# A change to a kernel

A Trainium2 kernel in raw Bass. Each change is traced through the code before it is run; then its result is given, and at the end why.

## The inputs

From the reference program:

~~~python
kernel_name = 'mk_lm_tower_d1_tok_ids1024_r4_de65ca'
~~~

The reference program's inputs, by name, type and shape:

~~~text
x: int32 [128, 128]
L0_tok_weight: float32 [32000, 256]
L0_attn_W_qkv: float32 [256, 768]
L0_attn_qn_w: float32 [256]
L0_attn_kn_w: float32 [256]
L0_attn_W_out: float32 [256, 256]
L0_attn_b_out: float32 [256]
L0_ffn_w_gate: int32 [768, 256]
L0_ffn_w_up: int32 [768, 256]
L0_ffn_w_down: int32 [256, 768]
~~~

## The kernel

This version passes the check below.

~~~python
from contextlib import ExitStack
import concourse.bass as bass
from concourse import mybir
ALU = mybir.AluOpType
ACT = mybir.ActivationFunctionType
F32 = mybir.dt.float32
F16 = mybir.dt.float16
BF16 = mybir.dt.bfloat16
I32 = mybir.dt.int32
U32 = mybir.dt.uint32
AX_X = mybir.AxisListType.X
P = 128
TILES = 2
BLOCK = 32
HEAD = 16
W_SCALE = 256.0
MAX_VAL = 448.0
MIN_POW = 2.0 ** -6
TO_ULP = 1.5 * 2.0 ** 20
EXPONENT = 0x7F800000
INT8 = 127.0
EPS_LN = 1e-5
EPS_RMS = 1e-6
EPS_DEN = 1e-6
class Group:
    def __init__(self, pair, offset):
        self.pair, self.offset = pair, offset
    def plus(self, n):
        return Group(self.pair, self.offset + n)
    @property
    def slot(self):
        return self.offset % 2
    def past(self, n):
        return not isinstance(self.pair, int) or self.offset >= n
    def count(self, per, done=0):
        return self.pair * (2 * per) + (self.offset * per + done)
    def slot_count(self, per, done=0):
        return self.pair * per + (self.offset // 2 * per + done)
def lm_tower(nc, tokens, table, w_qkv, qn_w, kn_w, norm_cols, w_out, b_out, w_gate, w_up, w_down, out):
    N, B = tokens.shape
    VOCAB, D = table.shape
    HID = w_gate.shape[1]
    NG = B // TILES
    C = D // P
    J = HID // P
    NB = TILES * D // BLOCK
    HC = P // HEAD
    TOK = TILES * P
    KVW = P + HC
    assert N == P and D == 256 and TILES == 2 and B % TILES == 0 and HID % P == 0
    ctx = ExitStack()
    with ctx:
        def sb(name, shape, dt):
            return ctx.enter_context(nc.sbuf_tensor(name, shape, dt))
        def ps(name, shape):
            return ctx.enter_context(nc.psum_tensor(name, shape, F32))
        def sem(name):
            return ctx.enter_context(nc.semaphore(name))
        idx_all = sb("idx_all", [P, B], I32)
        wqkv_f = sb("wqkv_f", [P, C, 3 * D], F32)
        wqkv_h = sb("wqkv_h", [P, C, 3 * D], F16)
        wqkv_l = sb("wqkv_l", [P, C, 3 * D], F16)
        wout_f = sb("wout_f", [P, C, D], F32)
        wout_h = sb("wout_h", [P, C, D], F16)
        wout_l = sb("wout_l", [P, C, D], F16)
        gate_i = sb("gate_i", [P, C, HID], I32)
        up_i = sb("up_i", [P, C, HID], I32)
        down_i = sb("down_i", [P, J, D], I32)
        gate_w = sb("gate_w", [P, C, HID], F16)
        up_w = sb("up_w", [P, C, HID], F16)
        down_w = sb("down_w", [P, J, D], F16)
        norm_row = sb("norm_row", [P, 2, D], F32)
        sign_row = sb("sign_row", [P, 2, D], F32)
        norm_col = sb("norm_col", [P, 2, C], F32)
        norm_abs = sb("norm_abs", [P, C], F32)
        norm_neg = sb("norm_neg", [P, C], F32)
        bias_row = sb("bias_row", [P, D], F32)
        ident = sb("ident", [P, P], F32)
        ones_col = sb("ones_col", [P, 1], F32)
        heads = sb("heads", [P, HC, HEAD], F32)
        kv_mask = sb("kv_mask", [P, C, P], F32)
        sum_mask = sb("sum_mask", [P, C, HC], F32)
        minus_half = sb("minus_half", [P, TILES], F32)
        plus_half = sb("plus_half", [P, TILES], F32)
        eps_ln = sb("eps_ln", [P, TILES], F32)
        eps_k = sb("eps_k", [P, TILES], F32)
        idx_now = sb("idx_now", [P, 2, TILES], I32)
        raw = sb("raw", [P, 2, TILES * D], F32)
        amax = sb("amax", [P, NB], F32)
        scale = sb("scale", [P, NB], F32)
        inv_scale = sb("inv_scale", [P, NB], F32)
        xs = sb("xs", [P, TILES * D], F32)
        pow2 = sb("pow2", [P, TILES * D], F32)
        magic = sb("magic", [P, TILES * D], F32)
        shifted = sb("shifted", [P, TILES * D], F32)
        grid = sb("grid", [P, TILES * D], F32)
        h0 = sb("h0", [P, 2, TILES * D], F32)
        stats1 = sb("stats1", [P, TILES, 6], F32)
        mv1 = sb("mv1", [P, TILES, 2], F32)
        var1 = sb("var1", [P, TILES], F32)
        rstd1 = sb("rstd1", [P, TILES], F32)
        xn = sb("xn", [P, TILES * D], F32)
        x_h = sb("x_h", [P, C, TOK], F16)
        x_l = sb("x_l", [P, C, TOK], F16)
        sq_junk = sb("sq_junk", [P, TILES, D], F32)
        k_ssq = sb("k_ssq", [P, TILES], F32)
        k_var = sb("k_var", [P, TILES], F32)
        k_relu = sb("k_relu", [P, TILES, D], F32)
        v_aug = sb("v_aug", [P, TILES, C, P + 1], F32)
        q_relu = sb("q_relu", [P, C, TOK], F32)
        q_sq = sb("q_sq", [P, C, TOK], F32)
        q_sum = sb("q_sum", [P, TOK], F32)
        q_var = sb("q_var", [P, TILES], F32)
        q_eps = sb("q_eps", [P, TILES], F32)
        kv = sb("kv", [P, TILES, C, KVW], F32)
        den = sb("den", [P, TILES, C, HC], F32)
        rec = sb("rec", [P, TILES, C, HC], F32)
        on = sb("on", [P, TILES, D], F32)
        o_h = sb("o_h", [P, C, TOK], F16)
        o_l = sb("o_l", [P, C, TOK], F16)
        h1 = sb("h1", [P, 2, TILES * D], F32)
        stats2 = sb("stats2", [P, TILES, 6], F32)
        mv2 = sb("mv2", [P, TILES, 2], F32)
        var2 = sb("var2", [P, TILES], F32)
        rstd2 = sb("rstd2", [P, TILES], F32)
        yn = sb("yn", [P, TILES * D], F32)
        y_h = sb("y_h", [P, C, TOK], F16)
        y_l = sb("y_l", [P, C, TOK], F16)
        sg = sb("sg", [P, 2, TOK], F32)
        hid = sb("hid", [P, 2, TOK], F32)
        hid_h = sb("hid_h", [P, J, TOK], F16)
        hid_l = sb("hid_l", [P, J, TOK], F16)
        result = sb("result", [P, 2, TILES * D], F32)
        ps_t = ps("ps_t", [P, C, TOK])
        ps_k = [ps(f"ps_k{t}", [P, 2 * D]) for t in range(TILES)]
        ps_q = ps("ps_q", [P, 2 * D])
        ps_s = ps("ps_s", [P, 2 * D])
        ps_g = [ps(f"ps_g{b}", [P, 2, TOK]) for b in range(2)]
        ps_d = ps("ps_d", [P, TILES, D])
        ps_kv = [ps_s, ps_k[0]]
        ps_o = [ps_s, ps_k[1]]
        small_landed = sem("small_landed")
        wqkv_landed = sem("wqkv_landed")
        wout_landed = sem("wout_landed")
        ffn_landed = sem("ffn_landed")
        idx_landed = sem("idx_landed")
        set_pool = sem("set_pool")
        set_dve = sem("set_dve")
        attn_ready = sem("attn_ready")
        ffn_w_ready = sem("ffn_w_ready")
        idx_staged = sem("idx_staged")
        rows_landed = [[sem(f"rows_landed_{s}{t}") for t in range(TILES)] for s in range(2)]
        amax_done = sem("amax_done")
        scale_done = sem("scale_done")
        inv_done = sem("inv_done")
        xs_done = sem("xs_done")
        pow2_done = sem("pow2_done")
        magic_done = sem("magic_done")
        shifted_done = sem("shifted_done")
        grid_done = sem("grid_done")
        h0_done = sem("h0_done")
        stats1_done = sem("stats1_done")
        mv1_done = sem("mv1_done")
        var1_done = sem("var1_done")
        rstd1_done = sem("rstd1_done")
        bias_done = sem("bias_done")
        xn_done = sem("xn_done")
        xt_done = sem("xt_done")
        xh_done = sem("xh_done")
        xl_done = sem("xl_done")
        kvp_done = sem("kvp_done")
        q_done = sem("q_done")
        ssq_done = sem("ssq_done")
        kr_done = sem("kr_done")
        kvar_done = sem("kvar_done")
        beta_done = sem("beta_done")
        v_done = sem("v_done")
        qr_done = sem("qr_done")
        qsq_done = sem("qsq_done")
        qsum_done = sem("qsum_done")
        qss_done = sem("qss_done")
        qvar_done = sem("qvar_done")
        qeps_done = sem("qeps_done")
        kvps_done = sem("kvps_done")
        kv_done = sem("kv_done")
        o_done = sem("o_done")
        den_done = sem("den_done")
        rec_done = sem("rec_done")
        on_done = sem("on_done")
        ot_done = sem("ot_done")
        oh_done = sem("oh_done")
        ol_done = sem("ol_done")
        proj_done = sem("proj_done")
        h1_done = sem("h1_done")
        stats2_done = sem("stats2_done")
        mv2_done = sem("mv2_done")
        var2_done = sem("var2_done")
        rstd2_done = sem("rstd2_done")
        yn_done = sem("yn_done")
        yt_done = sem("yt_done")
        yh_done = sem("yh_done")
        yl_done = sem("yl_done")
        gu_done = sem("gu_done")
        sg_done = sem("sg_done")
        hid_done = sem("hid_done")
        hh_done = sem("hh_done")
        hl_done = sem("hl_done")
        down_done = sem("down_done")
        res_done = sem("res_done")
        stored = [sem(f"stored_{s}") for s in range(2)]
        out_v = out.rearrange("(g t p) d -> g p t d", t=TILES, p=P)
        blocks = lambda ap: ap.rearrange("p (b e) -> p b e", e=BLOCK)
        def spread(ap):
            return ap.unsqueeze(2).to_broadcast([P, NB, BLOCK])
        FIRST_LOOP, LAST_LOOP = 3, NG - 4
        PAIRS = (LAST_LOOP - FIRST_LOOP + 1) // 2
        def run(eng, step):
            for g in range(-3, FIRST_LOOP):
                step(Group(0, g), True, g + 2 >= 0, g + 1 >= 0, g >= 0, g >= 1)
            with eng.Fori(0, PAIRS) as pair:
                for o in range(2):
                    step(Group(pair, FIRST_LOOP + o), True, True, True, True, True)
            for g in range(FIRST_LOOP + 2 * PAIRS, NG + 1):
                step(Group(0, g), g + 3 < NG, g + 2 < NG, g + 1 < NG, g < NG, True)
        block = ctx.enter_context(nc.Block())
        @block.sync
        def _(sp):
            sp.dma_start(idx_all[:, :], tokens).then_inc(idx_landed, 16)
            sp.dma_start(norm_row[:, 0, :], qn_w.partition_broadcast(P)).then_inc(small_landed, 16)
            sp.dma_start(norm_row[:, 1, :], kn_w.partition_broadcast(P)).then_inc(small_landed, 16)
            sp.dma_start(norm_col[:, :, :], norm_cols).then_inc(small_landed, 16)
            sp.dma_start(bias_row[:, :], b_out.partition_broadcast(P)).then_inc(small_landed, 16)
            sp.dma_start(wqkv_f[:, :, :], w_qkv.rearrange("(c p) n -> p c n", p=P)).then_inc(wqkv_landed, 16)
            sp.dma_start(wout_f[:, :, :], w_out.rearrange("(c p) n -> p c n", p=P)).then_inc(wout_landed, 16)
            sp.dma_start(gate_i[:, :, :], w_gate.rearrange("(c p) n -> p c n", p=P)).then_inc(ffn_landed, 16)
            sp.dma_start(up_i[:, :, :], w_up.rearrange("(c p) n -> p c n", p=P)).then_inc(ffn_landed, 16)
            sp.dma_start(down_i[:, :, :], w_down.rearrange("(j p) n -> p j n", p=P)).then_inc(ffn_landed, 16)
            def step(g, load, quant, attn, ffn, tail):
                if tail:
                    f = g.plus(-1)
                    sp.wait_ge(res_done, f.count(1, 1))
                    row = f.count(1)
                    src = result[:, f.slot, :].rearrange("p (t d) -> p t d", t=TILES)
                    if isinstance(row, int):
                        dst = out_v[row]
                    else:
                        dst = out_v[bass.ds(row, 1)].rearrange("g p t d -> (g p) t d")
                    sp.dma_start(dst, src).then_inc(stored[f.slot], 16)
            run(sp, step)
            for s in range(2):
                sp.wait_ge(stored[s], 16 * (NG // 2))
        @block.gpsimd
        def _(pool):
            pool.memset(ident[:, :], 0.0).then_inc(set_pool, 1)
            pool.memset(heads[:, :, :], 1.0).then_inc(set_pool, 1)
            pool.memset(ones_col[:, :], 1.0).then_inc(set_pool, 1)
            pool.memset(minus_half[:, :], -0.5).then_inc(set_pool, 1)
            pool.memset(plus_half[:, :], 0.5).then_inc(set_pool, 1)
            pool.memset(eps_ln[:, :], EPS_LN).then_inc(set_pool, 1)
            pool.memset(eps_k[:, :], EPS_RMS * W_SCALE ** 2).then_inc(set_pool, 1)
            pool.wait_ge(set_pool, 7)
            pool.affine_select(out=ident[:, :], in_=ident[:, :], compare_op=ALU.not_equal, fill=1.0,
                               base=0, pattern=[[-1, P]], channel_multiplier=1).then_inc(set_pool, 1)
            pool.affine_select(out=heads[:, :, :], in_=heads[:, :, :], compare_op=ALU.is_ge, fill=0.0,
                               base=0, pattern=[[-HEAD, HC], [0, HEAD]], channel_multiplier=1).then_inc(set_pool, 1)
            pool.wait_ge(set_pool, 9)
            pool.affine_select(out=heads[:, :, :], in_=heads[:, :, :], compare_op=ALU.is_ge, fill=0.0,
                               base=HEAD - 1, pattern=[[HEAD, HC], [0, HEAD]], channel_multiplier=-1).then_inc(set_pool, 1)
            pool.wait_ge(idx_landed, 16)
            def step(g, load, quant, attn, ffn, tail):
                n, q, a, f = g.plus(3), g.plus(2), g.plus(1), g
                def low_part(j):
                    pool.wait_ge(hh_done, f.count(J, j + 1))
                    pool.tensor_tensor(hid_l[:, j, :], hid[:, j % 2, :], hid_h[:, j, :],
                                       ALU.subtract).then_inc(hl_done, 1)
                if load:
                    cols = n.count(TILES)
                    if isinstance(cols, int):
                        src = idx_all[:, cols:cols + TILES]
                    else:
                        src = idx_all[:, bass.ds(cols, TILES)]
                    for t in range(TILES):
                        if n.past(2):
                            pool.wait_ge(rows_landed[n.slot][t], n.slot_count(16))
                    pool.tensor_copy(idx_now[:, n.slot, :], src).then_inc(idx_staged, 1)
                if ffn:
                    pool.wait_ge(mv2_done, f.count(TILES, TILES))
                    pool.tensor_tensor(var2[:, :], mv2[:, :, 1], eps_ln[:, :], ALU.add).then_inc(var2_done, 1)
                    pool.wait_ge(var2_done, f.count(1, 1))
                    if f.past(1):
                        pool.wait_ge(yn_done, f.count(TILES))
                    pool.tensor_tensor(rstd2[:, :], var2[:, :], minus_half[:, :], ALU.pow).then_inc(rstd2_done, 1)
                if load:
                    pool.wait_ge(idx_staged, n.count(1, 1))
                    if n.past(2):
                        pool.wait_ge(xs_done, n.count(1, -1))
                if quant:
                    pool.wait_ge(inv_done, q.count(1, 1))
                    if q.past(1):
                        pool.wait_ge(pow2_done, q.count(1))
                        pool.wait_ge(shifted_done, q.count(1))
                    pool.tensor_tensor(blocks(xs[:, :]), blocks(raw[:, q.slot, :]), spread(inv_scale[:, :]),
                                       ALU.mult).then_inc(xs_done, 1)
                if attn:
                    pool.wait_ge(ssq_done, a.count(TILES, TILES))
                    pool.tensor_tensor(k_var[:, :], k_ssq[:, :], eps_k[:, :], ALU.add).then_inc(kvar_done, 1)
                    pool.wait_ge(kvar_done, a.count(1, 1))
                    if a.past(1):
                        pool.wait_ge(kvps_done, a.count(TILES))
                    pool.tensor_tensor(v_aug[:, :, :, P], k_var[:, :].unsqueeze(2).to_broadcast([P, TILES, C]),
                                       minus_half[:, 0:1].unsqueeze(2).to_broadcast([P, TILES, C]),
                                       ALU.pow).then_inc(beta_done, 1)
                if load:
                    for t in range(TILES):
                        pool.indirect_dma_start(
                            raw[:, n.slot, t * D:(t + 1) * D], None, table,
                            bass.IndirectOffsetOnAxis(ap=idx_now[:, n.slot, t:t + 1].bitcast(U32), axis=0),
                        ).then_inc(rows_landed[n.slot][t], 16)
                if quant:
                    pool.wait_ge(magic_done, q.count(1, 1))
                    pool.tensor_tensor(shifted[:, :], xs[:, :], magic[:, :], ALU.add).then_inc(shifted_done, 1)
                if attn:
                    pool.wait_ge(qvar_done, a.count(1, 1))
                    if a.past(1):
                        pool.wait_ge(den_done, a.count(TILES))
                    pool.tensor_tensor(q_eps[:, :], q_var[:, :], plus_half[:, :], ALU.pow).then_inc(qeps_done, 1)
                if ffn:
                    low_part(0)
                if quant:
                    pool.wait_ge(shifted_done, q.count(1, 1))
                    pool.tensor_tensor(grid[:, :], shifted[:, :], magic[:, :], ALU.subtract).then_inc(grid_done, 1)
                if quant:
                    pool.wait_ge(grid_done, q.count(1, 1))
                    if q.past(2):
                        pool.wait_ge(h1_done, q.count(1, -1))
                    pool.tensor_tensor(blocks(h0[:, q.slot, :]), blocks(grid[:, :]), spread(scale[:, :]),
                                       ALU.mult).then_inc(h0_done, 1)
                if ffn:
                    low_part(1)
                    low_part(2)
                if quant:
                    pool.wait_ge(mv1_done, q.count(TILES, TILES))
                    pool.tensor_tensor(var1[:, :], mv1[:, :, 1], eps_ln[:, :], ALU.add).then_inc(var1_done, 1)
                    pool.wait_ge(var1_done, q.count(1, 1))
                    if q.past(1):
                        pool.wait_ge(xn_done, q.count(TILES))
                    pool.tensor_tensor(rstd1[:, :], var1[:, :], minus_half[:, :], ALU.pow).then_inc(rstd1_done, 1)
                if ffn:
                    low_part(3)
                    low_part(4)
                    low_part(5)
            run(pool, step)
        @block.scalar
        def _(act):
            act.wait_ge(ffn_landed, 48)
            act.activation(gate_w[:, :, :], gate_i[:, :, :], ACT.Copy).then_inc(ffn_w_ready, 1)
            act.activation(up_w[:, :, :], up_i[:, :, :], ACT.Copy).then_inc(ffn_w_ready, 1)
            act.activation(down_w[:, :, :], down_i[:, :, :], ACT.Copy).then_inc(ffn_w_ready, 1)
            def step(g, load, quant, attn, ffn, tail):
                a, f = g.plus(1), g
                def k_square(t):
                    act.wait_ge(kvp_done, a.count(TILES, t + 1))
                    act.activation(sq_junk[:, t, :], ps_k[t][:, 0:D], ACT.Square, scale=D ** -0.5,
                                   accum_out=k_ssq[:, t:t + 1]).then_inc(ssq_done, 1)
                def k_relu_tile(t):
                    if a.past(1):
                        act.wait_ge(kvps_done, a.count(TILES, t + 1 - TILES))
                    act.activation(k_relu[:, t, :], ps_k[t][:, 0:D], ACT.Relu).then_inc(kr_done, 1)
                def v_tile(t):
                    act.wait_ge(beta_done, a.count(1, 1))
                    act.activation(v_aug[:, t, :, 0:P], ps_k[t][:, D:2 * D].rearrange("p (c e) -> p c e", c=C),
                                   ACT.Copy, scale=v_aug[:, t, 0, P:P + 1]).then_inc(v_done, 1)
                def hidden(j):
                    act.wait_ge(gu_done, f.count(J, j + 1))
                    if f.past(1) or j >= 2:
                        act.wait_ge(hid_done, f.count(J, j + 1 - 2))
                    act.activation(sg[:, j % 2, :], ps_g[j % 2][:, 0, :], ACT.Silu,
                                   scale=1.0 / INT8).then_inc(sg_done, 1)
                def high_part(j):
                    act.wait_ge(hid_done, f.count(J, j + 1))
                    if f.past(1):
                        act.wait_ge(down_done, f.count(J, j + 1 - J))
                    act.activation(hid_h[:, j, :], hid[:, j % 2, :], ACT.Copy).then_inc(hh_done, 1)
                if attn:
                    act.wait_ge(xt_done, a.count(1, 1))
                    if a.past(1):
                        act.wait_ge(q_done, a.count(1))
                    act.activation(x_h[:, :, :], ps_t[:, :, :], ACT.Copy).then_inc(xh_done, 1)
                    k_square(0)
                    k_relu_tile(0)
                    k_square(1)
                if ffn:
                    act.wait_ge(yt_done, f.count(1, 1))
                    if f.past(1):
                        act.wait_ge(gu_done, f.count(J))
                    act.activation(y_h[:, :, :], ps_t[:, :, :], ACT.Copy).then_inc(yh_done, 1)
                if attn:
                    k_relu_tile(1)
                    v_tile(0)
                    v_tile(1)
                    act.wait_ge(q_done, a.count(1, 1))
                    if a.past(1):
                        act.wait_ge(o_done, a.count(TILES))
                    act.activation(q_relu[:, :, :], ps_q[:, :].rearrange("p (c n) -> p c n", c=C),
                                   ACT.Relu).then_inc(qr_done, 1)
                if ffn:
                    hidden(0)
                if attn:
                    if a.past(1):
                        act.wait_ge(qsum_done, a.count(1))
                    act.activation(q_sq[:, :, :], ps_q[:, :].rearrange("p (c n) -> p c n", c=C),
                                   ACT.Square).then_inc(qsq_done, 1)
                if ffn:
                    high_part(0)
                    hidden(1)
                    high_part(1)
                    hidden(2)
                    high_part(2)
                    hidden(3)
                if attn:
                    act.wait_ge(ot_done, a.count(1, 1))
                    if a.past(1):
                        act.wait_ge(proj_done, a.count(1))
                    act.activation(o_h[:, :, :], ps_t[:, :, :], ACT.Copy).then_inc(oh_done, 1)
                if ffn:
                    hidden(4)
                    high_part(3)
                    hidden(5)
                    high_part(4)
                    high_part(5)
            run(act, step)
        @block.vector
        def _(dve):
            done = [0]
            def chain(ins):
                done[0] += 1
                ins.then_inc(set_dve, 1)
                dve.wait_ge(set_dve, done[0])
            dve.wait_ge(small_landed, 64)
            chain(dve.tensor_scalar(sign_row[:, :, :], norm_row[:, :, :], 0.0, 2.0 * W_SCALE, ALU.is_ge, ALU.mult))
            chain(dve.tensor_scalar(sign_row[:, :, :], sign_row[:, :, :], -W_SCALE, None, ALU.add))
            chain(dve.tensor_tensor(norm_abs[:, :], norm_col[:, 0, :], norm_col[:, 1, :], ALU.mult))
            chain(dve.tensor_scalar(norm_neg[:, :], norm_abs[:, :], -1.0, None, ALU.mult))
            chain(dve.tensor_tensor(norm_abs[:, :], norm_abs[:, :], norm_neg[:, :], ALU.max))
            dve.wait_ge(wqkv_landed, 16)
            for c in range(C):
                chain(dve.tensor_tensor(wqkv_f[:, c, 0:2 * D], wqkv_f[:, c, 0:2 * D],
                                        sign_row[:, :, :].rearrange("p a d -> p (a d)"), ALU.mult))
                chain(dve.tensor_scalar(wqkv_f[:, c, 2 * D:3 * D], wqkv_f[:, c, 2 * D:3 * D], W_SCALE, None, ALU.mult))
            chain(dve.tensor_copy(wqkv_h[:, :, :], wqkv_f[:, :, :]))
            chain(dve.tensor_tensor(wqkv_l[:, :, :], wqkv_f[:, :, :], wqkv_h[:, :, :], ALU.subtract))
            dve.wait_ge(wout_landed, 16)
            chain(dve.tensor_scalar(wout_f[:, :, :], wout_f[:, :, :], W_SCALE, None, ALU.mult))
            chain(dve.tensor_copy(wout_h[:, :, :], wout_f[:, :, :]))
            chain(dve.tensor_tensor(wout_l[:, :, :], wout_f[:, :, :], wout_h[:, :, :], ALU.subtract))
            dve.wait_ge(set_pool, 10)
            for c in range(C):
                chain(dve.tensor_scalar(kv_mask[:, c, :], heads[:, :, :].rearrange("p h e -> p (h e)"),
                                        norm_abs[:, c:c + 1], None, ALU.mult))
                chain(dve.tensor_scalar(sum_mask[:, c, :], heads[:, :, 0], norm_abs[:, c:c + 1], None, ALU.mult))
            dve.sem_inc(attn_ready, 1)
            def step(g, load, quant, attn, ffn, tail):
                q, a, f, b = g.plus(2), g.plus(1), g, g.plus(-1)
                def hidden(j):
                    dve.wait_ge(sg_done, f.count(J, j + 1))
                    if f.past(1) or j >= 2:
                        dve.wait_ge(hl_done, f.count(J, j + 1 - 2))
                    dve.scalar_tensor_tensor(hid[:, j % 2, :], ps_g[j % 2][:, 1, :], 0.5 / INT8, sg[:, j % 2, :],
                                             ALU.mult, ALU.mult).then_inc(hid_done, 1)
                def kv_out(t):
                    dve.wait_ge(kvps_done, a.count(TILES, t + 1))
                    if a.past(1):
                        dve.wait_ge(o_done, a.count(TILES, t + 1 - TILES))
                    src = ps_kv[t][:, 0:C * (P + 1)].rearrange("p (c e) -> p c e", c=C)
                    dve.tensor_tensor(kv[:, t, :, 0:P], src[:, :, 0:P], kv_mask[:, :, :], ALU.mult).then_inc(kv_done, 1)
                    dve.tensor_tensor(kv[:, t, :, P:KVW], src[:, :, P:P + 1].to_broadcast([P, C, HC]),
                                      sum_mask[:, :, :], ALU.mult).then_inc(kv_done, 1)
                def normalise():
                    dve.wait_ge(qeps_done, a.count(1, 1))
                    for t in range(TILES):
                        dve.wait_ge(o_done, a.count(TILES, t + 1))
                        src = ps_o[t][:, 0:C * KVW].rearrange("p (c e) -> p c e", c=C)
                        dve.tensor_scalar(den[:, t, :, :], src[:, :, P:KVW], q_eps[:, t:t + 1], None,
                                          ALU.add).then_inc(den_done, 1)
                    for t in range(TILES):
                        dve.wait_ge(den_done, a.count(TILES, t + 1))
                        dve.reciprocal(rec[:, t, :, :], den[:, t, :, :]).then_inc(rec_done, 1)
                    if a.past(1):
                        dve.wait_ge(ot_done, a.count(1))
                    for t in range(TILES):
                        dve.wait_ge(rec_done, a.count(TILES, t + 1))
                        src = ps_o[t][:, 0:C * KVW].rearrange("p (c e) -> p c e", c=C)
                        dve.tensor_tensor(on[:, t, :].rearrange("p (c h e) -> p c h e", c=C, h=HC),
                                          src[:, :, 0:P].rearrange("p c (h e) -> p c h e", h=HC),
                                          rec[:, t, :, :].unsqueeze(3).to_broadcast([P, C, HC, HEAD]),
                                          ALU.mult).then_inc(on_done, 1)
                if ffn:
                    dve.wait_ge(proj_done, f.count(1, 1))
                    dve.wait_ge(bias_done, f.count(1, 1))
                    dve.scalar_tensor_tensor(h1[:, f.slot, :], ps_q[:, :], W_SCALE ** -2, h0[:, f.slot, :],
                                             ALU.mult, ALU.add).then_inc(h1_done, 1)
                    dve.wait_ge(h1_done, f.count(1, 1))
                    for t in range(TILES):
                        dve.bn_stats(stats2[:, t, :], h1[:, f.slot, t * D:(t + 1) * D]).then_inc(stats2_done, 1)
                    if f.past(1):
                        dve.wait_ge(var2_done, f.count(1))
                    dve.wait_ge(stats2_done, f.count(TILES, TILES))
                if attn:
                    dve.wait_ge(xh_done, a.count(1, 1))
                    dve.tensor_tensor(x_l[:, :, :], ps_t[:, :, :], x_h[:, :, :], ALU.subtract).then_inc(xl_done, 1)
                if ffn:
                    for t in range(TILES):
                        dve.bn_aggr(mv2[:, t, :], stats2[:, t, :]).then_inc(mv2_done, 1)
                if quant:
                    for t in range(TILES):
                        dve.wait_ge(rows_landed[q.slot][t], q.slot_count(16, 16))
                    dve.tensor_reduce(amax[:, :], blocks(raw[:, q.slot, :]), AX_X, ALU.max,
                                      apply_absolute_value=True).then_inc(amax_done, 1)
                    dve.wait_ge(amax_done, q.count(1, 1))
                    if q.past(1):
                        dve.wait_ge(h0_done, q.count(1))
                    dve.tensor_scalar(scale[:, :], amax[:, :], 1.0 / MAX_VAL, 2.0 ** -126, ALU.mult,
                                      ALU.max).then_inc(scale_done, 1)
                    dve.wait_ge(scale_done, q.count(1, 1))
                    if q.past(1):
                        dve.wait_ge(xs_done, q.count(1))
                    dve.reciprocal(inv_scale[:, :], scale[:, :]).then_inc(inv_done, 1)
                if ffn:
                    dve.wait_ge(rstd2_done, f.count(1, 1))
                    for t in range(TILES):
                        dve.tensor_scalar(yn[:, t * D:(t + 1) * D], h1[:, f.slot, t * D:(t + 1) * D],
                                          mv2[:, t, 0:1], rstd2[:, t:t + 1], ALU.subtract,
                                          ALU.mult).then_inc(yn_done, 1)
                if quant:
                    dve.wait_ge(xs_done, q.count(1, 1))
                    dve.tensor_scalar(pow2[:, :].bitcast(I32), xs[:, :].bitcast(I32), EXPONENT, None,
                                      ALU.bitwise_and).then_inc(pow2_done, 1)
                    dve.wait_ge(pow2_done, q.count(1, 1))
                    if q.past(1):
                        dve.wait_ge(grid_done, q.count(1))
                    dve.tensor_scalar(magic[:, :], pow2[:, :], MIN_POW, TO_ULP, ALU.max, ALU.mult).then_inc(magic_done, 1)
                if attn:
                    dve.wait_ge(xn_done, a.count(TILES, TILES))
                    rows = h0[:, a.slot, :].rearrange("p (t d) -> p t d", t=TILES)
                    dve.tensor_tensor(rows, rows, bias_row[:, :].unsqueeze(1).to_broadcast([P, TILES, D]),
                                      ALU.add).then_inc(bias_done, 1)
                if ffn:
                    dve.wait_ge(yh_done, f.count(1, 1))
                    dve.tensor_tensor(y_l[:, :, :], ps_t[:, :, :], y_h[:, :, :], ALU.subtract).then_inc(yl_done, 1)
                if tail:
                    dve.wait_ge(down_done, b.count(J, J))
                    if b.past(2):
                        dve.wait_ge(stored[b.slot], b.slot_count(16))
                    dve.scalar_tensor_tensor(result[:, b.slot, :], ps_d[:, :, :].rearrange("p t d -> p (t d)"),
                                             2.0 / INT8, h1[:, b.slot, :], ALU.mult, ALU.add).then_inc(res_done, 1)
                if ffn:
                    hidden(0)
                if attn:
                    dve.wait_ge(qsq_done, a.count(1, 1))
                    if a.past(1):
                        dve.wait_ge(qss_done, a.count(1))
                    dve.tensor_tensor(q_sum[:, :], q_sq[:, 0, :], q_sq[:, 1, :], ALU.add).then_inc(qsum_done, 1)
                    kv_out(0)
                    kv_out(1)
                if attn:
                    dve.wait_ge(qss_done, a.count(1, 1))
                    dve.tensor_scalar(q_var[:, :], ps_q[:, 0:TILES], EPS_DEN ** 2 / D,
                                      EPS_DEN ** 2 * EPS_RMS * W_SCALE ** 2, ALU.mult, ALU.add).then_inc(qvar_done, 1)
                if ffn:
                    hidden(1)
                if attn:
                    normalise()
                if ffn:
                    hidden(2)
                if quant:
                    dve.wait_ge(h0_done, q.count(1, 1))
                    for t in range(TILES):
                        dve.bn_stats(stats1[:, t, :], h0[:, q.slot, t * D:(t + 1) * D]).then_inc(stats1_done, 1)
                    dve.wait_ge(stats1_done, q.count(TILES, TILES))
                if ffn:
                    hidden(3)
                if quant:
                    for t in range(TILES):
                        dve.bn_aggr(mv1[:, t, :], stats1[:, t, :]).then_inc(mv1_done, 1)
                if attn:
                    dve.wait_ge(oh_done, a.count(1, 1))
                    dve.tensor_tensor(o_l[:, :, :], ps_t[:, :, :], o_h[:, :, :], ALU.subtract).then_inc(ol_done, 1)
                if ffn:
                    hidden(4)
                if quant:
                    dve.wait_ge(rstd1_done, q.count(1, 1))
                    if q.past(1):
                        dve.wait_ge(xt_done, q.count(1))
                    for t in range(TILES):
                        dve.tensor_scalar(xn[:, t * D:(t + 1) * D], h0[:, q.slot, t * D:(t + 1) * D],
                                          mv1[:, t, 0:1], rstd1[:, t:t + 1], ALU.subtract,
                                          ALU.mult).then_inc(xn_done, 1)
                if ffn:
                    hidden(5)
            run(dve, step)
        @block.tensor
        def _(pe):
            pe.wait_ge(attn_ready, 1)
            pe.wait_ge(set_pool, 10)
            pe.wait_ge(ffn_w_ready, 3)
            def transposes(src):
                for c in range(C):
                    for t in range(TILES):
                        last = pe.transpose(ps_t[:, c, t * P:(t + 1) * P],
                                            src[:, t * D + c * P:t * D + (c + 1) * P], ident[:, :])
                return last
            def high_products(dst, x, w_h, w_l):
                for c in range(C):
                    pe.matmul(dst, *order(x, w_h, c), start=(c == 0), stop=False)
                    pe.matmul(dst, *order(x, w_l, c), start=False, stop=False)
            def low_products(dst, x, w_h):
                for c in range(C):
                    last = pe.matmul(dst, *order(x, w_h, c), start=False, stop=(c == C - 1))
                return last
            def order(x, w, c):
                return (w(c), x(c)) if x(c).shape[1] == TOK else (x(c), w(c))
            def step(g, load, quant, attn, ffn, tail):
                a, f, b = g.plus(1), g, g.plus(-1)
                def project_kv(t):
                    if t == 0:
                        if a.past(1):
                            pe.wait_ge(kv_done, a.count(2 * TILES))
                    else:
                        if a.past(1):
                            pe.wait_ge(on_done, a.count(TILES))
                    xt = [lambda c, s=s: s[:, c, t * P:(t + 1) * P] for s in (x_h, x_l)]
                    w = [lambda c, s=s: s[:, c, D:3 * D] for s in (wqkv_h, wqkv_l)]
                    if t == 0:
                        pe.wait_ge(xh_done, a.count(1, 1))
                    high_products(ps_k[t][:, :], xt[0], w[0], w[1])
                    if t == 0:
                        pe.wait_ge(xl_done, a.count(1, 1))
                    low_products(ps_k[t][:, :], xt[1], w[0]).then_inc(kvp_done, 1)
                def down(fg, j):
                    pe.wait_ge(hl_done, fg.count(J, j + 1))
                    if j == 0:
                        if fg.past(1):
                            pe.wait_ge(res_done, fg.count(1))
                    for t in range(TILES):
                        for n, part in enumerate((hid_h, hid_l)):
                            last = pe.matmul(ps_d[:, t, :], part[:, j, t * P:(t + 1) * P], down_w[:, j, :],
                                             start=(j == 0 and t == 0 and n == 0),
                                             stop=(j == J - 1 and t == TILES - 1 and n == 1), skip_group_check=True)
                    last.then_inc(down_done, 1)
                def gate_up(j):
                    if f.past(1) or j >= 2:
                        pe.wait_ge(hid_done, f.count(J, j + 1 - 2))
                    for part in (y_h, y_l):
                        if j == 0 and part is y_h:
                            pe.wait_ge(yh_done, f.count(1, 1))
                        if j == 0 and part is y_l:
                            pe.wait_ge(yl_done, f.count(1, 1))
                        for m, w in enumerate((gate_w, up_w)):
                            for c in range(C):
                                last = pe.matmul(ps_g[j % 2][:, m, :], w[:, c, j * P:(j + 1) * P], part[:, c, :],
                                                 start=(part is y_h and m == 0 and c == 0),
                                                 stop=(part is y_l and m == 1 and c == C - 1), skip_group_check=True)
                    last.then_inc(gu_done, 1)
                def kv_product(t):
                    pe.wait_ge(v_done, a.count(TILES, t + 1))
                    for c in range(C):
                        last = pe.matmul(ps_kv[t][:, c * (P + 1):(c + 1) * (P + 1)],
                                         k_relu[:, t, c * P:(c + 1) * P], v_aug[:, t, c, :], start=True, stop=True)
                    last.then_inc(kvps_done, 1)
                def attend(t):
                    pe.wait_ge(kv_done, a.count(2 * TILES, 2 * t + 2))
                    for c in range(C):
                        last = pe.matmul(ps_o[t][:, c * KVW:(c + 1) * KVW], q_relu[:, c, t * P:(t + 1) * P],
                                         kv[:, t, c, :], start=True, stop=True)
                    last.then_inc(o_done, 1)
                if attn:
                    pe.wait_ge(xn_done, a.count(TILES, TILES))
                    if a.past(1):
                        pe.wait_ge(ol_done, a.count(1))
                    transposes(xn).then_inc(xt_done, 1)
                if tail:
                    down(b, 2)
                    down(b, 3)
                    down(b, 4)
                if attn:
                    project_kv(0)
                    project_kv(1)
                if ffn:
                    pe.wait_ge(yn_done, f.count(TILES, TILES))
                    if attn:
                        pe.wait_ge(xl_done, a.count(1, 1))
                    else:
                        pe.wait_ge(ol_done, f.count(1, 1))
                    transposes(yn).then_inc(yt_done, 1)
                if tail:
                    down(b, 5)
                if attn:
                    if a.past(1):
                        pe.wait_ge(h1_done, a.count(1))
                    for m in range(C):
                        w = [lambda c, s=s: s[:, c, m * P:(m + 1) * P] for s in (wqkv_h, wqkv_l)]
                        xt = [lambda c, s=s: s[:, c, :] for s in (x_h, x_l)]
                        high_products(ps_q[:, m * TOK:(m + 1) * TOK], xt[0], w[0], w[1])
                        last = low_products(ps_q[:, m * TOK:(m + 1) * TOK], xt[1], w[0])
                    last.then_inc(q_done, 1)
                if ffn:
                    gate_up(0)
                if attn:
                    if a.past(1):
                        pe.wait_ge(on_done, a.count(TILES, 1 - TILES))
                    kv_product(0)
                    kv_product(1)
                if ffn:
                    gate_up(1)
                if attn:
                    pe.wait_ge(qsum_done, a.count(1, 1))
                    for t in range(TILES):
                        last = pe.matmul(ps_q[:, t:t + 1], q_sum[:, t * P:(t + 1) * P], ones_col[:, :],
                                         start=True, stop=True)
                    last.then_inc(qss_done, 1)
                    attend(0)
                    attend(1)
                if ffn:
                    gate_up(2)
                    down(f, 0)
                    gate_up(3)
                if attn:
                    pe.wait_ge(on_done, a.count(TILES, TILES))
                    if ffn:
                        pe.wait_ge(yl_done, f.count(1, 1))
                    transposes(on[:, :, :].rearrange("p t d -> p (t d)")).then_inc(ot_done, 1)
                if ffn:
                    gate_up(4)
                    down(f, 1)
                    gate_up(5)
                if attn:
                    pe.wait_ge(qvar_done, a.count(1, 1))
                    w = [lambda c, s=s: s[:, c, :] for s in (wout_h, wout_l)]
                    for t in range(TILES):
                        ot = [lambda c, s=s: s[:, c, t * P:(t + 1) * P] for s in (o_h, o_l)]
                        if t == 0:
                            pe.wait_ge(oh_done, a.count(1, 1))
                        high_products(ps_q[:, t * D:(t + 1) * D], ot[0], w[0], w[1])
                        if t == 0:
                            pe.wait_ge(ol_done, a.count(1, 1))
                        last = low_products(ps_q[:, t * D:(t + 1) * D], ot[1], w[0])
                    last.then_inc(proj_done, 1)
            run(pe, step)
def kernel(**inputs):
    import numpy as np
    import concourse.bacc as bacc
    from concourse import mybir as mb
    from concourse.bass_utils import run_bass_kernel_spmd
    nc = bacc.Bacc("TRN2", target_bir_lowering=False, num_devices=1)
    laid_out = {
        "tokens": np.asarray(inputs["x"]).T,
        "table": np.asarray(inputs["L0_tok_weight"]),
        "w_qkv": np.asarray(inputs["L0_attn_W_qkv"]),
        "qn_w": np.asarray(inputs["L0_attn_qn_w"]),
        "kn_w": np.asarray(inputs["L0_attn_kn_w"]),
        "norm_cols": np.stack([np.asarray(inputs["L0_attn_qn_w"]), np.asarray(inputs["L0_attn_kn_w"])])
        .reshape(2, -1, 128).transpose(2, 0, 1),
        "w_out": np.asarray(inputs["L0_attn_W_out"]),
        "b_out": np.asarray(inputs["L0_attn_b_out"]),
        "w_gate": np.asarray(inputs["L0_ffn_w_gate"]).T,
        "w_up": np.asarray(inputs["L0_ffn_w_up"]).T,
        "w_down": np.asarray(inputs["L0_ffn_w_down"]).T,
    }
    arrays, args = {}, []
    for name, a in laid_out.items():
        a = np.ascontiguousarray(a)
        arrays[name] = a
        args.append(nc.dram_tensor(name, a.shape, mb.dt.from_np(a.dtype), kind="ExternalInput").ap())
    n, b = laid_out["tokens"].shape
    d = laid_out["table"].shape[1]
    args.append(nc.dram_tensor("out", (b * n, d), mb.dt.float32, kind="ExternalOutput").ap())
    lm_tower(nc, *args)
    r = run_bass_kernel_spmd(nc, [arrays], core_ids=[0])
    return r.results[0]["out"].reshape(b, n, d)
~~~

## The check

Each version is built for the chip and then run in the instruction-level simulator with its race detector on. The run must end, and the outputs must be finite and agree with the reference within bounds. A version can fail by a data race, a semaphore race, a deadlock, NaN or inf, wrong values, a read of memory that it has not written, or a refusal by the build. The simulator fills memory that was never written with NaN and refuses most reads of bytes that still belong to an earlier tile.

## Change 1, to the kernel above

~~~diff
--- before.py
+++ after.py
@@ -273,6 +273,11 @@
                     pool.wait_ge(hh_done, f.count(J, j + 1))
                     pool.tensor_tensor(hid_l[:, j, :], hid[:, j % 2, :], hid_h[:, j, :],
                                        ALU.subtract).then_inc(hl_done, 1)
+                def gather(t):
+                    pool.indirect_dma_start(
+                        raw[:, n.slot, t * D:(t + 1) * D], None, table,
+                        bass.IndirectOffsetOnAxis(ap=idx_now[:, n.slot, t:t + 1].bitcast(U32), axis=0),
+                    ).then_inc(rows_landed[n.slot][t], 16)
                 if load:
                     cols = n.count(TILES)
                     if isinstance(cols, int):
@@ -310,22 +315,9 @@
                     pool.tensor_tensor(v_aug[:, :, :, P], k_var[:, :].unsqueeze(2).to_broadcast([P, TILES, C]),
                                        minus_half[:, 0:1].unsqueeze(2).to_broadcast([P, TILES, C]),
                                        ALU.pow).then_inc(beta_done, 1)
-                if load:
-                    for t in range(TILES):
-                        pool.indirect_dma_start(
-                            raw[:, n.slot, t * D:(t + 1) * D], None, table,
-                            bass.IndirectOffsetOnAxis(ap=idx_now[:, n.slot, t:t + 1].bitcast(U32), axis=0),
-                        ).then_inc(rows_landed[n.slot][t], 16)
                 if quant:
                     pool.wait_ge(magic_done, q.count(1, 1))
                     pool.tensor_tensor(shifted[:, :], xs[:, :], magic[:, :], ALU.add).then_inc(shifted_done, 1)
-                if attn:
-                    pool.wait_ge(qvar_done, a.count(1, 1))
-                    if a.past(1):
-                        pool.wait_ge(den_done, a.count(TILES))
-                    pool.tensor_tensor(q_eps[:, :], q_var[:, :], plus_half[:, :], ALU.pow).then_inc(qeps_done, 1)
-                if ffn:
-                    low_part(0)
                 if quant:
                     pool.wait_ge(shifted_done, q.count(1, 1))
                     pool.tensor_tensor(grid[:, :], shifted[:, :], magic[:, :], ALU.subtract).then_inc(grid_done, 1)
@@ -335,9 +327,17 @@
                         pool.wait_ge(h1_done, q.count(1, -1))
                     pool.tensor_tensor(blocks(h0[:, q.slot, :]), blocks(grid[:, :]), spread(scale[:, :]),
                                        ALU.mult).then_inc(h0_done, 1)
+                if attn:
+                    pool.wait_ge(qvar_done, a.count(1, 1))
+                    if a.past(1):
+                        pool.wait_ge(den_done, a.count(TILES))
+                    pool.tensor_tensor(q_eps[:, :], q_var[:, :], plus_half[:, :], ALU.pow).then_inc(qeps_done, 1)
+                if ffn:
+                    low_part(0)
+                if load:
+                    gather(0)
                 if ffn:
                     low_part(1)
-                    low_part(2)
                 if quant:
                     pool.wait_ge(mv1_done, q.count(TILES, TILES))
                     pool.tensor_tensor(var1[:, :], mv1[:, :, 1], eps_ln[:, :], ALU.add).then_inc(var1_done, 1)
@@ -345,7 +345,10 @@
                     if q.past(1):
                         pool.wait_ge(xn_done, q.count(TILES))
                     pool.tensor_tensor(rstd1[:, :], var1[:, :], minus_half[:, :], ALU.pow).then_inc(rstd1_done, 1)
-                if ffn:
+                if load:
+                    gather(1)
+                if ffn:
+                    low_part(2)
                     low_part(3)
                     low_part(4)
                     low_part(5)
@@ -556,11 +559,11 @@
                 if ffn:
                     hidden(0)
                 if attn:
+                    kv_out(0)
                     dve.wait_ge(qsq_done, a.count(1, 1))
                     if a.past(1):
                         dve.wait_ge(qss_done, a.count(1))
                     dve.tensor_tensor(q_sum[:, :], q_sq[:, 0, :], q_sq[:, 1, :], ALU.add).then_inc(qsum_done, 1)
-                    kv_out(0)
                     kv_out(1)
                 if attn:
                     dve.wait_ge(qss_done, a.count(1, 1))
@@ -570,18 +573,18 @@
                     hidden(1)
                 if attn:
                     normalise()
-                if ffn:
-                    hidden(2)
                 if quant:
                     dve.wait_ge(h0_done, q.count(1, 1))
                     for t in range(TILES):
                         dve.bn_stats(stats1[:, t, :], h0[:, q.slot, t * D:(t + 1) * D]).then_inc(stats1_done, 1)
                     dve.wait_ge(stats1_done, q.count(TILES, TILES))
                 if ffn:
+                    hidden(2)
+                if quant:
+                    for t in range(TILES):
+                        dve.bn_aggr(mv1[:, t, :], stats1[:, t, :]).then_inc(mv1_done, 1)
+                if ffn:
                     hidden(3)
-                if quant:
-                    for t in range(TILES):
-                        dve.bn_aggr(mv1[:, t, :], stats1[:, t, :]).then_inc(mv1_done, 1)
                 if attn:
                     dve.wait_ge(oh_done, a.count(1, 1))
                     dve.tensor_tensor(o_l[:, :, :], ps_t[:, :, :], o_h[:, :, :], ALU.subtract).then_inc(ol_done, 1)
@@ -685,6 +688,8 @@
                 if attn:
                     project_kv(0)
                     project_kv(1)
+                if tail:
+                    down(b, 5)
                 if ffn:
                     pe.wait_ge(yn_done, f.count(TILES, TILES))
                     if attn:
@@ -692,8 +697,6 @@
                     else:
                         pe.wait_ge(ol_done, f.count(1, 1))
                     transposes(yn).then_inc(yt_done, 1)
-                if tail:
-                    down(b, 5)
                 if attn:
                     if a.past(1):
                         pe.wait_ge(h1_done, a.count(1))
@@ -713,12 +716,12 @@
                 if ffn:
                     gate_up(1)
                 if attn:
+                    attend(0)
                     pe.wait_ge(qsum_done, a.count(1, 1))
                     for t in range(TILES):
                         last = pe.matmul(ps_q[:, t:t + 1], q_sum[:, t * P:(t + 1) * P], ones_col[:, :],
                                          start=True, stop=True)
                     last.then_inc(qss_done, 1)
-                    attend(0)
                     attend(1)
                 if ffn:
                     gate_up(2)
~~~

### Trace

1. Hunks in order.
 - Pool: a helper `gather(t)` is added. It fills `raw[:, n.slot, ...]` from `idx_now` and increments `rows_landed[n.slot][t]`.
 - Pool: the two gathers leave their place after `beta_done`. The `q_eps` block and `low_part(0)` leave their place between `shifted` and `grid`.
 - Pool: `q_eps`, `low_part(0)` and `gather(0)` now stand after `h0`. `low_part(2)` leaves the pair with `low_part(1)`.
 - Pool: `gather(1)` and then `low_part(2)` stand after `rstd1`.
 - DVE: `kv_out(0)` moves before the `qsq_done` wait and `q_sum`.
 - DVE: `hidden(2)` moves between `bn_stats` and `bn_aggr` of `stats1`, and `hidden(3)` after `bn_aggr`.
 - PE: `down(b, 5)` moves before the `yn` transposes.
 - PE: `attend(0)` moves before the `qsum_done` wait and the `ps_q[:, t:t + 1]` matmuls.

2. Gathers: is `raw[:, n.slot]` free, and is the index staged? Both waits, `idx_staged` at `n.count(1, 1)` and `xs_done` at `n.count(1, -1)`, remain earlier in Pool's stream. For n = 2 (g = -1), `xs_done >= 1` says that group 0's multiply has read slot 0. DVE's `tensor_reduce` of that slot precedes it through `inv_done`. `idx_now[:, n.slot]` is next rewritten two steps later, behind `rows_landed` at `n.slot_count(16)`. DVE reads these rows as q one step later, behind `q.slot_count(16, 16)`. Each slot and tile has its own semaphore, and one gather is in flight on each. The move delays the rows and leaves their order intact.

3. Pool reorder: can it wait in a circle with DVE?
 - `h0` waits for `h1_done` at q.count(1,-1) = g+1. That is group g's `h1`, the first ffn work of DVE's step. `grid` needs `magic_done`, which comes before DVE's attention block.
 - `q_eps` needs `qvar_done`. DVE issues it after `q_sum` and `kv_out(1)`, neither of which needs later Pool work.
 - `normalise()` needs `qeps_done`, and Pool reaches it after `h0`, which does not depend on `normalise()`.
 - `var1` waits for `mv1_done`, which now follows `hidden(2)`. `hidden(2)` needs `hl_done` at f.count(6,1), from `low_part(0)`, which stands earlier on Pool. It also needs `sg_done` 3, from `gate_up(2)`, whose own wait is `hid_done` 1.
 - `hidden(3)` needs `low_part(1)`, ahead of `var1`. `hidden(4)` needs `low_part(2)`, after `rstd1`, whose `mv1_done` is given before `hidden(3)`.
 No cycle is present.

4. DVE `stats1` reorder: `dve.wait_ge(stats1_done, q.count(TILES, TILES))` still precedes `bn_aggr`, so `hidden(2)` between them touches neither `stats1` nor `mv1`. `mv1` from the previous group was last read by `xn` on DVE, for whose `xn_done` DVE waits in its attention block, and by `var1` on Pool, before `rstd1_done`, on which DVE waited.

5. PE `down(b, 5)`: it waits for `hl_done` at 6 of group g-1, from `low_part(5)` at the end of Pool's previous step. That step's Pool work needs nothing from this step's `yn` transposes. The writes go to `ps_d`; DVE's tail waits for `down_done` at b.count(6,6), so the order within that bank holds.

6. `kv_out(0)` on DVE: its own waits, `kvps_done` and `o_done`, travel with it. It reads `ps_s`, while `q_sum` reads `q_sq`; nothing is shared. PE's `attend(0)` writes `ps_s` only after `kv_done` at 2, which both of its reads have incremented.

7. `attend(0)` on PE: which wait covers each operand? It reads `kv[:, 0, c, :]`, covered by `pe.wait_ge(kv_done, a.count(2 * TILES, 2 * t + 2))`. It also reads `q_relu[:, c, 0:P]`, written by ACT with `.then_inc(qr_done, 1)`. A search of the streams finds no wait on `qr_done`. Before the change, the cover was indirect: ACT issues `q_relu` and then `q_sq`; DVE waits for `qsq_done`, makes `q_sum` and increments `qsum_done`; PE waits for `qsum_done` ahead of both attends. The moved `attend(0)` no longer has the `qsum_done` wait in front, and the moved `kv_out(0)` no longer has `qsq_done` in front of its `kv_done` increments. Does another path remain?

8. Middle trip, g = 3, a = 4: DVE runs `hidden(0)` just before `kv_out(0)`, behind `sg_done` at f.count(6,1) = 19. ACT's `hidden(0)` stands directly after `q_relu` in its stream, and the Trainium skill gives ScalarE a strict FIFO queue. The path is `q_relu`, `sg`, `hidden(0)`, `kv_out(0)`, `kv_done`, `attend(0)`. It leans on ACT finishing `q_relu` before `sg`, as the old path leaned on `q_relu` before `q_sq`. The steady state is covered in this way, and so is every step with both attn and ffn.

9. First attention trip, g = -1, a = 0: `run` passes attn = (g+1 >= 0) = True and ffn = (g >= 0) = False. DVE has no `hidden(0)`, ACT has no `hidden(0)`, and PE has no `gate_up`.
 - ACT: `v_tile(0)` (v_done 1), `v_tile(1)` (v_done 2), wait `q_done` 1, `q_relu`, `q_sq`.
 - PE: q products (q_done 1), `kv_product(0)` after v_done 1, `kv_product(1)` after v_done 2, then `attend(0)` after kv_done 2.
 - DVE: `kv_out(0)` after kvps_done 1, giving kv_done 2.
 The latest ACT event behind kv_done 2 and PE's own position is `v_tile(1)`. `q_relu` comes after it.

10. Could another DVE or Pool wait at g = -1 reach past `q_relu`? Before `kv_out(0)` DVE waits for `xh_done`, `rows_landed`, `xs_done` and `xn_done`; Pool's `xs` waits for `inv_done`, and Pool's `beta` for `ssq_done`. All of these lie at or before ACT's `k_square` and `v_tile` work. The conditions `a.past(1)` are false for a = 0. So PE's read of `q_relu` and ACT's write of it are unordered: 512 fp32 per partition written, with tile 0's two 128-column slices read.

11. What would the read return? After `v_tile(1)`, ACT starts `q_relu` at once, about half a microsecond for 512 elements, while PE and DVE finish `kv_product` and `kv_out(0)`. The two ends lie close in time. If PE wins, the bytes were never written and hold NaN; if ACT wins, the values are right but the accesses are still unordered. `attend(1)` still follows `qsum_done` and is covered.

12. The `ps_q` matmuls into columns 0:2 still wait for `qsum_done`, behind ACT's reads of `ps_q`. ACT's next write of `q_relu` waits for `o_done` at a.count(2). Those edges hold.

13. Weighing: no cycle of waits, no illegal operand and no changed arithmetic was found. The one fault is certain on every schedule as a missing order: at g = -1, `attend(0)` reads `q_relu` with nothing ordering it after ACT's write. With the race detector on, a data race on `q_relu` is expected first; an unwritten read is the less likely form.

Verdict before the run: it fails with a data race (chance of passing: 5 in 100).

### Result

The version failed with a data race.

~~~text
RaceCondition: Single-core race (core 0)
READ(q_relu) without proper synchronization with prior op WRITE(q_relu) which is Activation instruction #11, but this READ is only synchronized with Activation instructions through #10.
Prior Instruction I-610 : ACT Activation wait:S[q_done]>=1 out=[dt.float32@q_relu_set:[[512, 128], [1, 512]]] in=[dt.float32@ps_q_set:[[512, 128], [1, 512]], 0, 1, 0] func=ActivationFunctionType.Relu  update:S[qr_done]++1
Current Instruction I-2035 :  PE Matmult wait:S[kv_done]>=2 out=[dt.float32@ps_s_set:[[512, 128], [1, 136]]] in=[dt.float32@kv_set:[[544, 128], [1, 136]], dt.float32@q_relu_set:[[512, 128], [1, 128]]] start_tensor_calc=True stop_tensor_calc=True tile_size=(128, 128) tile_position=(0, 0) 
~~~

## Trying a fix

Steps 7 to 9 of the trace found this fault: at `g = -1`, `kv_done` 2 covers ACT only through instruction #10, `v_tile(1)`, while I-610, #11, writes `q_relu`. PE's I-2035 in the moved `attend(0)` reads it. PE needs a wait on `qr_done` there.

~~~diff
--- before.py
+++ after.py
@@ -717,4 +717,5 @@
                     gate_up(1)
                 if attn:
+                    pe.wait_ge(qr_done, a.count(1, 1))
                     attend(0)
                     pe.wait_ge(qsum_done, a.count(1, 1))
~~~

`qr_done` rises once per attention group, so `a.count(1, 1)` names this group's write. ACT reaches `q_relu` after `q_done` and the previous group's `o_done`, both from earlier PE work, so no circle forms. The next increment follows this group's `o_done`, hence the new wait, which rules out a semaphore race. Both attends are covered. The remaining risk is a second fault hidden behind the first; the moved gathers, `stats1` and `down(b, 5)` keep their waits. Chance of passing: 93 in 100.

The patched version passed the check.

The run confirms that the patched version passes the check, with the rest of change 1 in place; it was not run on a chip. The patch cures the fault, and both moves around `attend(0)` stay. The try's "`kv_done` 2 covers ACT only through instruction #10" is false: that reaches `v_tile(0)`, and PE's wait on `v_done` 2 reaches `v_tile(1)`.

## Why change 1 failed

The rule, from the message and the code: a read on one engine needs a wait, direct or through other semaphores, that reaches the write on the other engine or a later compute instruction of that engine's in-order stream. Before the change the `qsum_done` wait stood ahead of both attends and reached `q_relu` through ACT's later `q_sq`. The Trainium skill's architecture page says that engines synchronize only through semaphores, so on a chip PE could read stale or unwritten `q_relu`; whether it does depends on timing (not run).

The trace in hindsight. The forecast was right. Steps 9 and 10 decided it, and they hold: the trace named the tensor, the consumer and the step before the run. The passing run of the patched version, which adds only this wait, settles the doubts of steps 2 to 6 and 12 as far as the simulator goes. Step 8's claim that later steps are covered through `hidden(0)` stays untested: the failing run stopped at an earlier pair, and the patched version has a direct wait in every step. Step 11's timing estimate was a guess and carries no weight. The trace named no second fault, and none showed.

To carry over. When a consumer is moved ahead of a wait, list every operand which that wait covered indirectly, and follow the cover in every kind of step, the first and last ones included, where optional blocks are absent. A semaphore that is incremented and never awaited is a place to look: if another engine reads what that instruction writes, the cover, if any, is indirect.
